# A change to a kernel

A Trainium2 kernel in Tile for eight cores. Each change is traced through the code before it is run; then its result is given, and at the end why.

## The inputs

From the reference program:

~~~python
kernel_name = 'mk_adj_resnorm_d2_adj_r2_045291'
_drawn_inputs = setup_float32
def setup_float32(seed: int=0):
    np.random.seed(seed)
    _w = jnp.asarray
    def _rec_inputs():
        import jax
        import jax.numpy as jnp
        _gk = jax.random.key(0)
        x = -8.776e-05 + 1 * jax.random.normal(jax.random.fold_in(_gk, 1), (10000, 128), jnp.float32)
        _a = jax.random.bernoulli(jax.random.fold_in(_gk, 2), 0.0002, (10000, 10000))
        _a = jnp.logical_or(_a, jnp.eye(10000, dtype=bool))
        _af = _a.astype(jnp.float32)
        _af = _af * jax.random.uniform(jax.random.fold_in(_gk, 3), (10000, 10000), jnp.float32, 0.05, 1)
        adj = _af
        return (x, adj)
    x, adj = _rec_inputs()
    def _L0_gnn_setup():
        import jax, jax.numpy as jnp
        import numpy as np
        N_USER = 10000
        N_ITEM = 10000
        HID = 128
        key = jax.random.key(0)
        k1, k2, k3, k4, k5, k6, k7 = jax.random.split(key, 7)
        scale = 1.0 / np.sqrt(HID)
        return {'user_feat': jax.random.normal(k1, (N_USER, HID), dtype=jnp.float32), 'item_feat': jax.random.normal(k2, (N_ITEM, HID), dtype=jnp.float32), 'adj': jax.random.uniform(k3, (N_USER, N_ITEM), dtype=jnp.float32), 'W_item': jax.random.uniform(k4, (HID, HID), dtype=jnp.float32, minval=-scale, maxval=scale), 'b_item': jax.random.uniform(k5, (HID,), dtype=jnp.float32, minval=-scale, maxval=scale), 'W_user': jax.random.uniform(k6, (HID, HID), dtype=jnp.float32, minval=-scale, maxval=scale), 'b_user': jax.random.uniform(k7, (HID,), dtype=jnp.float32, minval=-scale, maxval=scale)}
    _L0_gnn_all = _L0_gnn_setup()
    _L0_gnn_in = {k: v for k, v in _L0_gnn_all.items() if k in ('item_feat', 'W_item', 'b_item', 'W_user', 'b_user')}
    del _L0_gnn_all
    def _L1_gnn_setup():
        import jax, jax.numpy as jnp
        import numpy as np
        N = 4096
        F_IN = 128
        F_OUT = 128
        key = jax.random.key(0)
        k1, k2, k3 = jax.random.split(key, 3)
        H = jax.random.normal(k1, (N, F_IN), dtype=jnp.float32)
        A_tilde = jax.random.uniform(k2, (N, N), dtype=jnp.float32)
        limit = np.sqrt(6.0 / (F_IN + F_OUT)).astype(np.float32)
        W = jax.random.uniform(k3, (F_IN, F_OUT), dtype=jnp.float32, minval=-limit, maxval=limit)
        return {'H': H, 'A_tilde': A_tilde, 'W': W}
    _L1_gnn_all = _L1_gnn_setup()
    _L1_gnn_in = {k: v for k, v in _L1_gnn_all.items() if k in ('W',)}
    del _L1_gnn_all
    return {'x': x, 'adj': adj, 'L0_gnn_item_feat': _L0_gnn_in['item_feat'], 'L0_gnn_W_item': _L0_gnn_in['W_item'], 'L0_gnn_b_item': _L0_gnn_in['b_item'], 'L0_gnn_W_user': _L0_gnn_in['W_user'], 'L0_gnn_b_user': _L0_gnn_in['b_user'], 'L1_gnn_W': _L1_gnn_in['W']}
def setup_float32(seed=0):
    import zlib
    import numpy as np
    out = dict(_drawn_inputs(seed))
    spreads = {}
    factors = {}
    for name, (base, spread) in spreads.items():
        noise = np.random.default_rng([zlib.crc32(name.encode()), seed]).standard_normal(out[name].shape)
        drawn = base * np.exp(spread * noise) if base else spread * noise
        out[name] = jnp.asarray(drawn.astype(out[name].dtype))
    for name, factor in factors.items():
        out[name] = (out[name] * factor).astype(out[name].dtype)
    return out
def setup_inputs():
    return {k: jnp.asarray(v).astype(jnp.bfloat16) for k, v in setup_float32(0).items()}
~~~

## The kernel

This version passes the check below.

~~~python
import heapq
import concourse.bass as bass
from concourse import mybir
from concourse.masks import make_identity
BF, F32, U32 = mybir.dt.bfloat16, mybir.dt.float32, mybir.dt.uint32
ACTF = mybir.ActivationFunctionType
ALU = mybir.AluOpType
NT = 10
SLOTS = 42
DEPTH = 3
GROUPS = [list(range(8))]
def input_shard_spec():
    rows = (("core_a", "core_b", "hbm"), None)
    return {"x": rows, "adj": rows}
ORDER = (9, 0, 1, 2, 3, 4, 5, 6, 7, 8)
RELOAD = ((9, 5), (0, 5))
TILES = ORDER + tuple(t for t, _ in RELOAD)
HALVED = (1, 2, 3)
def _plan(slots=SLOTS, t0=8.7, f_end=16.9, a1=24.7, dt=7.75, mm=0.0664, y_lag=7.2, dvt=0.605):
    mms = lambda p: 8 if p < 9 else 7
    seq = [(i, p, h) for i in range(NT) for h in ((1, 2) if i in HALVED else (0,)) for p in range(10)]
    for i, (t, first) in enumerate(RELOAD):
        seq += [(NT + i, p, 0) for p in ORDER[first:]]
    dropped = {(t, p) for t, first in RELOAD for p in ORDER[first:]}
    nload = NT + len(RELOAD)
    arr = [t0, a1, a1 + dt + 1.0] + [None] * (nload - 3)
    clock = {"pe": 0.0, "dve": 0.0}
    tdone, have, l1end, y = {}, {}, [None] * NT, [None] * NT
    nfree, freed = slots, []
    ti = 0
    l1 = [0, 0]
    tr_at, w_at, chain = {}, {}, {}
    done2, order = set(), []
    while len(done2) < 100:
        eng = "pe" if clock["pe"] <= clock["dve"] else "dve"
        now = clock[eng]
        cands = []
        if eng == "dve":
            for t, (k, at) in chain.items():
                cands.append((at, 0, ("c", t, k)))
            if ti < len(seq):
                i, p, h = seq[ti]
                if arr[i] is not None and (h == 2 or nfree > 0 or freed):
                    at = arr[i] - (dt / 2 if h == 1 else 0)
                    if h != 2 and nfree == 0:
                        at = max(at, freed[0])
                    cands.append((at, 1, ("T", i, p, h)))
        else:
            for t, at in tr_at.items():
                cands.append((at, 0, ("tr", t)))
            for t, at in w_at.items():
                cands.append((at, 0, ("w", t)))
            i, p = l1
            t = ORDER[i] if i < NT else None
            if (t, p) in tdone:
                f = 0 if i else t0 + (f_end - t0) * (p + 1) / 10 + 2.2
                cands.append((max(f, tdone[t, p]), 1, ("l1", t, p)))
            best = None
            for t in ORDER:
                if l1end[t] is None:
                    continue
                for p in ORDER:
                    if (t, p) not in done2 and y[p] is not None and (t, p) in have:
                        k = (max(y[p], have[t, p], now), 2, ("l2", t, p))
                        if best is None or k[0] < best[0]:
                            best = k
            if best:
                cands.append(best)
        live = [c for c in cands if c[0] <= now + 1e-6]
        if not live:
            other = clock["dve" if eng == "pe" else "pe"]
            clock[eng] = min([c[0] for c in cands] + [max(other, now) + 0.05])
            continue
        _, _, op = min(live, key=lambda c: (c[1], c[0]))
        order.append(op)
        kind, t = op[0], op[1]
        if kind == "T":
            i, p, h = op[1:]
            t = TILES[i]
            if h != 2:
                if nfree > 0:
                    nfree -= 1
                else:
                    heapq.heappop(freed)
            clock[eng] = now + (0.34 if h else 0.74 if t == 9 else dvt)
            if h != 1:
                tdone[t, p] = have[t, p] = clock[eng] + 0.1
                if p == 9 and i + 3 < nload:
                    arr[i + 3] = max(arr[i + 2] + dt + 0.73, clock[eng] + 1.8 + dt)
            ti += 1
        elif kind == "c":
            if op[2] == 0:
                clock[eng] = now + 0.73
                chain[t] = (1, now + 0.73 + 0.65)
            else:
                del chain[t]
                clock[eng] = now + 0.53
                y[t] = now + 0.53 + y_lag + (0.6 if t == ORDER[0] else 0)
        elif kind == "tr":
            del tr_at[t]
            clock[eng] = now + 0.07
            w_at[t] = now + 0.5
        elif kind == "w":
            del w_at[t]
            clock[eng] = now + 0.27
            chain[t] = (0, now + 0.27 + 0.35)
        elif kind == "l1":
            clock[eng] = now + mms(op[2]) * mm
            if op[1:] in dropped:
                del have[op[1:]]
                heapq.heappush(freed, clock[eng] + 0.2)
            l1[1] += 1
            if op[2] == 9:
                l1[:] = [l1[0] + 1, 0]
                l1end[t] = clock[eng]
                tr_at[t] = clock[eng] + 0.45
        else:
            clock[eng] = now + mms(op[2]) * mm
            done2.add(op[1:])
            heapq.heappush(freed, clock[eng] + 0.2)
    cutoff = next(i for i, op in enumerate(order) if op[0] == "l2" and op[2] == ORDER[-1])
    rest = [op for op in order[cutoff:] if op[0] == "l2"]
    assert len(rest) == len(order) - cutoff
    rem = {}
    for op in rest:
        rem.setdefault(op[1], []).append(op)
    tiles, mixed = sorted(rem, key=lambda t: (len(rem[t]), t)), []
    if NT - 1 in tiles[-3:]:
        tiles.remove(NT - 1)
        tiles.insert(NT - 4, NT - 1)
    for k, t in enumerate(tiles):
        due = round((k + 1) * (len(rest) - 4) / len(tiles))
        while len(mixed) + len(rem[t]) < due:
            fillers = [u for u in tiles[k + 1:] if len(rem[u]) > 1]
            if not fillers:
                break
            busy = tiles[k - 1] % 3 if k and mixed[-1][1] == tiles[k - 1] else -1
            filler = max(fillers, key=lambda u: (u % 3 != busy, len(rem[u])))
            mixed.append(rem[filler].pop(0))
        mixed += rem[t]
    return order[:cutoff] + mixed
def _kts(p):
    if p < 9:
        return [(2 * h + cc, par, 4 * h + 2 * cc + par, 38 * h + 4 * p + 2 * cc + par)
                for h in range(2) for cc in range(2) for par in range(2)]
    return [(0, 0, 0, 36), (0, 1, 1, 37), (1, 0, 2, 74), (1, 1, 3, 75), (2, 0, 4, 76), (2, 1, 5, 77)]
def kernel(tc, ins, outs):
    nc = tc.nc
    x, adj, feat = ins["x"], ins["adj"], ins["L0_gnn_item_feat"]
    out = outs[0]
    order = _plan()
    with (
        tc.sbuf_pool(name="const", bufs=1) as cp,
        tc.sbuf_pool(name="raw", bufs=3) as rp,
        tc.sbuf_pool(name="pieces", bufs=SLOTS) as pp,
        tc.sbuf_pool(name="small", bufs=3) as sp,
        tc.psum_pool(name="acc2", bufs=1) as ps2,
        tc.psum_pool(name="acc1", bufs=2) as ps1,
        tc.psum_pool(name="epi", bufs=1) as pse,
        tc.psum_pool(name="epo", bufs=2) as pso,
    ):
        ident = cp.tile([128, 128], BF, name="ident")
        make_identity(nc, ident[:])
        zero = cp.tile([128, 512], BF, name="zero")
        nc.vector.memset(zero[:], 0.0)
        eps = cp.tile([128, 1], F32, name="eps")
        nc.vector.memset(eps[:], 1e-5)
        warm = cp.tile([128, 1], F32, name="warm")
        nc.scalar.activation(out=warm[:], in_=eps[:], func=ACTF.Sqrt)
        one_row = cp.tile([1, 128], BF, name="one_row")
        nc.vector.memset(one_row[:], 1.0)
        b_rows = cp.tile([1, 2, 128], BF, name="b_rows")
        biases = cp.tile([128, 2, 128], BF, name="biases")
        wi_n = cp.tile([128, 128], BF, name="wi_n")
        wu_n = cp.tile([128, 128], BF, name="wu_n")
        w1 = cp.tile([128, 128], BF, name="w1")
        xs = cp.tile([128, NT, 128], BF, name="xs")
        def load_params():
            g = nc.gpsimd
            g.memset(fleft[:], 0.0)
            g.memset(xs[96:128, 9, :], 0.0)
            for dst, src in short_x_parts():
                g.dma_start(out=dst, in_=src)
            g.dma_start(out=fleft[0::8, 0:128],
                        in_=bass.AP(feat, 1248 * 128, [[1250 * 128, 8], [128, 2], [1, 128]]))
            g.dma_start(out=fleft[0::8, 128:129], in_=ones16[:])
            g.memset(feats[:, :, 128:129], 1.0)
            nc.scalar.dma_start(out=b_rows[:, 0, :], in_=bass.AP(ins["L0_gnn_b_item"], 0, [[0, 1], [1, 128]]))
            nc.scalar.dma_start(out=b_rows[:, 1, :], in_=bass.AP(ins["L0_gnn_b_user"], 0, [[0, 1], [1, 128]]))
            nc.scalar.dma_start(out=wi_n[:], in_=ins["L0_gnn_W_item"][:, :])
            nc.scalar.dma_start(out=wu_n[:], in_=ins["L0_gnn_W_user"][:, :])
        def x_parts(lo, hi):
            for s in range(8):
                h, q = divmod(s, 4)
                yield (xs[16 * s:16 * s + 16, lo:hi, :],
                       bass.AP(x, (38 * h + 4 * lo + q) * 128, [[76 * 128, 16], [4 * 128, hi - lo], [1, 128]]))
        def short_x_parts():
            for s in range(6):
                row, step = (38 * (s // 2) + 36 + s % 2, 76) if s < 4 else (1216 + s - 4, 2)
                yield xs[16 * s:16 * s + 16, 9, :], bass.AP(x, row * 128, [[step * 128, 16], [1, 128]])
            yield xs[96:98, 9, :], x[1248:1250, :]
        def late_parts():
            yield from x_parts(2, 4)
            yield from x_parts(4, 9)
            yield w1[:], ins["L1_gnn_W"][:, :]
        feats = cp.tile([128, 78, 129], BF, name="feats")
        fleft = cp.tile([128, 129], BF, name="fleft")
        yt = [cp.tile([128, 8 if t < 9 else 6, 128], BF, name=f"yt{t}") for t in range(NT)]
        yleft = cp.tile([128, 128], BF, name="yleft")
        nc.gpsimd.memset(yleft[:], 0.0)
        ones16 = cp.tile([16, 1], BF, name="ones16")
        nc.vector.memset(ones16[:], 1.0)
        def after(op, gate):
            tc.add_manual_dep(op.ins, gate.ins.name,
                              mybir.DependencyInfo(mybir.DependencyClass.Sync, mybir.DependencyReason.DATA),
                              reason="placed by hand")
        bulk, held = [], {}
        def bulk_load(out, in_):
            d = nc.sync.dma_start(out=out, in_=in_)
            size = out.shape[0] * out.shape[1]
            ahead = size
            for prev, n in reversed(bulk):
                ahead += n
                if ahead > DEPTH * 128 * 2500:
                    after(d, prev)
                    held["by"] = prev
                    break
            bulk.append((d, size))
            return d
        gates, late = {}, late_parts()
        def load(i):
            t = TILES[i]
            raw = rp.tile([128, 4, 2500], BF, name="raw")
            for q in range(4):
                if t < 9 or q < 2:
                    row, step = 4 * t + q, 38
                elif q == 2:
                    row, step = 1216, 1
                else:
                    nc.vector.memset(raw[:, 3, :].bitcast(U32), 0)
                    for a in range(4):
                        nc.gpsimd.dma_start(out=raw[32 * a:32 * a + 2, 3, :],
                                          in_=bass.AP(adj, 1248 * 10000 + 2500 * a, [[10000, 2], [1, 2500]]))
                    continue
                src = bass.AP(adj, row * 10000, [[2500, 4], [step * 10000, 32], [1, 2500]])
                gates[i, q] = bulk_load(raw[:, q, :], src)
                if i >= 2:
                    part = next(late, None)
                    if part is not None:
                        after(nc.sync.dma_start(out=part[0], in_=part[1]), held["by"])
            return raw
        def load_feats():
            st = rp.tile([128, 78, 128], BF, name="raw")
            later = []
            for n, (lo, hi) in enumerate(((0, 8), (38, 46), (8, 16), (46, 54), (16, 24), (54, 62),
                                          (24, 32), (62, 70), (32, 38), (70, 76))):
                src = bass.AP(feat, lo * 128, [[1250 * 128, 8], [76 * 128, 16], [1, (hi - lo) * 128]])
                bulk_load(st[:, lo:hi, :].rearrange("p s k -> p (s k)"), src)
                if n < 6:
                    nc.scalar.copy(out=feats[:, lo:hi, 0:128], in_=st[:, lo:hi, :])
                else:
                    later.append((lo, hi))
            src = bass.AP(feat, 1216 * 128, [[1250 * 128, 8], [2 * 128, 16], [1, 2 * 128]])
            nc.sync.dma_start(out=st[:, 76:78, :].rearrange("p s k -> p (s k)"), in_=src)
            later.append((76, 78))
            return [(feats[:, lo:hi, 0:128], st[:, lo:hi, :]) for lo, hi in later]
        pieces, lefts = {}, {}
        def transposes(t, p, raw, part):
            rw = raw[:].rearrange("p q n -> p (q n)").bitcast(U32)
            rq = rw.rearrange("p (qh x) -> p qh x", qh=8)
            body = rq[:, :, 0:608].rearrange("p qh (d hc cc) -> p hc cc qh d", d=16, hc=2)
            def put(dst, c, n, src):
                o = dst[:].rearrange("p c m two -> p (c m two)").bitcast(U32).rearrange("p (c m) -> p c m", m=128)[:, c:c + n]
                if t < 9:
                    lo, hi = ((0, 4), (0, 2), (2, 4))[part]
                    nc.vector.transpose(out=o.rearrange("p c (hb q d) -> p c q d hb", hb=2, q=4)[:, :, lo:hi],
                                        in_=src(2 * lo, 2 * hi))
                else:
                    nc.vector.transpose(out=o[:, :, 0:64].rearrange("p c (hb q d) -> p c q d hb", hb=2, q=2), in_=src(0, 4))
                    nc.vector.transpose(out=o[:, :, 64:96].rearrange("p c (hb d) -> p c d hb", hb=2), in_=src(4, 6))
                    nc.vector.transpose(out=o[:, :, 96:128], in_=src(6, 8))
            if part != 2:
                pieces[t, p] = pp.tile([128, 4, 128, 2], BF, name="pc")
            pc = pieces[t, p]
            if p < 9:
                put(pc, 0, 4, lambda a, b: body[:, :, 2 * p:2 * p + 2, a:b])
                return
            put(pc, 0, 2, lambda a, b: body[:, :, 18, a:b])
            put(pc, 2, 1, lambda a, b: rq[:, a:b, 608:624])
            if part != 1:
                lsrc = raw[:].rearrange("p q (h x) -> p (q h) x", h=2)[:, :, 1248:1250].unsqueeze(3).broadcast_to([128, 8, 2, 8])
                ldst = pc[:, 3, 0:64, :].rearrange("p a b -> p (a b)")
                if t < 9:
                    nc.vector.transpose(out=ldst.rearrange("p (hb q d) -> p q d hb", hb=2, q=4), in_=lsrc)
                else:
                    nc.vector.transpose(out=ldst[:, 0:64].rearrange("p (hb q d) -> p q d hb", hb=2, q=2), in_=lsrc[:, 0:4])
                    nc.vector.transpose(out=ldst[:, 64:96].rearrange("p (hb d) -> p d hb", hb=2), in_=lsrc[:, 4:6])
                    nc.vector.transpose(out=ldst[:, 96:128], in_=lsrc[:, 6:8])
        acc2 = [ps2.tile([128, 512], F32, name=f"acc2_{b}") for b in range(3)]
        x1d = cp.tile([128, NT, 128], F32, name="x1d")
        deg = cp.tile([128, NT, 2], F32, name="deg")
        w3 = cp.tile([128, 3, 128], BF, name="w3")
        acc1, zt, xts, os_, chains = {}, {}, {}, {}, {}
        with tc.collective(replica_groups=GROUPS, shared_outs=[y[:] for y in yt] + [yleft[:]], sems=11) as cc:
            def mm1(t, p):
                if p == 0:
                    acc1[t] = ps1.tile([128, 129], F32, name="acc1")
                kts = _kts(p)
                for n, (c, par, _, f) in enumerate(kts):
                    nc.tensor.matmul(acc1[t][:], lhsT=pieces[t, p][:, c, :, par], rhs=feats[:, f, :],
                                     start=(p == 0 and n == 0), stop=False)
                if p == 9:
                    left = pieces[t, 9][:, 3, 0:64, :].rearrange("p a b -> p (a b)")
                    nc.tensor.matmul(acc1[t][:], lhsT=left, rhs=fleft[:], start=False, stop=True)
            def epi1_transpose(t):
                a = acc1[t]
                zb = sp.tile([128, 128], BF, name="zb")
                nc.scalar.copy(out=zb[:], in_=a[:, 0:128])
                rs = deg[:, t, 0:1]
                nc.scalar.copy(out=rs, in_=a[:, 128:129])
                bb = sp.tile([128, 128], BF, name="bb")
                nc.scalar.activation(out=bb[:], in_=biases[:, 0, :], func=ACTF.Copy, scale=rs)
                ztp = pse.tile([128, 128], BF, name="ztp")
                nc.tensor.transpose(ztp[:], zb[:], ident[:])
                z = sp.tile([128, 128], BF, name="zt")
                nc.scalar.copy(out=z[:], in_=ztp[:])
                nc.scalar.activation(out=deg[:, t, 1:2], in_=rs, func=ACTF.Copy, scale=1e-5)
                zt[t] = (z, bb)
            def epi1_user(t):
                xtp = pse.tile([128, 128], BF, name="ztp")
                nc.tensor.transpose(xtp[:], xs[:, t, :], ident[:])
                xt = sp.tile([128, 128], BF, name="xt")
                nc.scalar.copy(out=xt[:], in_=xtp[:])
                xts[t] = xt[:]
            def epi1_rest(t):
                z, bb = zt[t]
                n = 128 if t < 9 else 98
                o = pso.tile([128, 128], F32, name="o")
                nc.tensor.matmul(o[:], lhsT=ident[:], rhs=biases[:, 1, :], start=True, stop=False)
                nc.tensor.matmul(o[:], lhsT=xts[t], rhs=w3[:, 1, :], start=False, stop=False)
                nc.tensor.matmul(o[:], lhsT=ident[:], rhs=bb[:], start=False, stop=False)
                nc.tensor.matmul(o[:], lhsT=z[:], rhs=w3[:, 0, :], start=False, stop=True)
                os_[t] = (o, n)
            def chain(t):
                o, n = os_[t]
                v = sp.tile([128, 128], F32, name="v")
                nc.vector.scalar_tensor_tensor(out=v[:n], in0=o[:n], scalar=0.0, in1=xs[:n, t, :], op0=ALU.max, op1=ALU.add)
                st = sp.tile([128, nc.vector.BN_STATS_DIM], F32, name="st")
                nc.vector.bn_stats(out=st[:n], in_=v[:n])
                mv = sp.tile([128, nc.vector.BN_AGGR_DIM], F32, name="mv")
                nc.vector.bn_aggr(out=mv[:n], in_=st[:n])
                sd = sp.tile([128, 1], F32, name="sd")
                nc.scalar.activation(out=sd[:n], in_=mv[:n, 1:2], func=ACTF.Sqrt, scale=deg[:n, t, 0:1], bias=deg[:n, t, 1:2])
                yield
                r2 = sp.tile([128, 2], F32, name="r2")
                nc.vector.reciprocal(out=r2[:n, 0:1], in_=sd[:n])
                yb = cp.tile([128, 128], BF, name="send", bufs=4)
                nc.vector.tensor_scalar(out=yb[:n], in0=v[:n], scalar1=mv[:n, 0:1], scalar2=r2[:n, 0:1],
                                        op0=ALU.subtract, op1=ALU.mult)
                nc.vector.tensor_tensor(out=r2[:n, 1:2], in0=r2[:n, 0:1], in1=deg[:n, t, 0:1], op=ALU.mult)
                ns = 8 if t < 9 else 6
                inc = cc.remote_dma_broadcast_einops(
                    yt[t][:], yb[0:16 * ns], remote_sem=cc.sems[t],
                    repeat="R (s d) k -> S (R d) s k", sizes=dict(s=ns, d=16))
                cc.wait_inc(cc.sems[t], inc, acquire=[yt[t][:]])
                if t == 9:
                    inc = cc.remote_dma_broadcast_einops(
                        yleft[0::8], yb[96:98], remote_sem=cc.sems[10], repeat="R p k -> S (R p) k")
                    cc.wait_inc(cc.sems[10], inc, acquire=[yleft[:]])
                nc.gpsimd.tensor_scalar(out=x1d[:n, t, :], in0=v[:n], scalar1=mv[:n, 0:1], scalar2=r2[:n, 1:2],
                                        op0=ALU.subtract, op1=ALU.mult)
                yield
            def mm2(t, p):
                n = 128 if t < 9 else 98
                a = acc2[t % 3][:, (t // 3) * 128:(t // 3) * 128 + n]
                for c, par, ys, _ in _kts(p):
                    nc.tensor.matmul(a, lhsT=yt[p][:, ys, :], rhs=pieces[t, p][:, c, 0:n, par],
                                     start=False, stop=False, skip_group_check=True)
                if p == 9:
                    left = pieces[t, 9][:, 3, 0:64, :].rearrange("p a b -> p (a b)")
                    nc.tensor.matmul(a, lhsT=yleft[:], rhs=left[:, 0:n], start=False, stop=True, skip_group_check=True)
            def warm_up(n, gate=None):
                for i in range(n):
                    m = nc.tensor.matmul(acc2[i % 3][:], lhsT=zero[:, 0:128], rhs=zero[:], start=False, stop=False, skip_group_check=True)
                    if gate is not None and i == 0:
                        after(m, gate)
            def w_transposes():
                tp = pse.tile([128, 3, 128], BF, name="ztp")
                for i, src in enumerate((wi_n[:], wu_n[:], xs[:, ORDER[0], :])):
                    nc.tensor.transpose(tp[:, i, :], src, ident[:])
                nc.vector.tensor_copy(out=w3[:], in_=tp[:])
                for i in range(2):
                    o = pso.tile([128, 128], F32, name="o")
                    nc.tensor.matmul(o[:], lhsT=one_row[:], rhs=b_rows[:, i, :], start=True, stop=True)
                    nc.vector.tensor_copy(out=biases[:, i, :], in_=o[:])
                xts[ORDER[0]] = w3[:, 2, :]
            raws = {}
            def transpose_op(i, p, part):
                transposes(TILES[i], p, raws[i], part)
                if p == 9 and part != 1 and i + 3 < NT + len(RELOAD):
                    raws[i + 3] = load(i + 3)
            left2 = {t: 10 for t in range(NT)}
            last_send = max(i for i, op in enumerate(order) if op[0] == "c")
            with tc.manual_schedule(engines={mybir.EngineType.PE, mybir.EngineType.DVE, mybir.EngineType.SP}):
                raws[0] = load(0)
                load_params()
                feat_copies = load_feats()
                raws[1] = load(1)
                for dst, src in x_parts(0, 2):
                    after(nc.gpsimd.dma_start(out=dst, in_=src), gates[1, 0])
                raws[2] = load(2)
                for b in range(3):
                    nc.tensor.matmul(acc2[b][:], lhsT=zero[:, 0:128], rhs=zero[:], start=True, stop=False, skip_group_check=True)
                warm_up(8, gates[0, 1])
                for op in order[:last_send + 1]:
                    kind, t = op[:2]
                    if kind == "T":
                        transpose_op(*op[1:])
                        if op[1:3] == (0, 9):
                            for dst, src in feat_copies:
                                nc.vector.tensor_copy(out=dst, in_=src)
                    elif kind == "l1":
                        mm1(t, op[2])
                        if op[2] == (8 if t == ORDER[1] else 4) and t != ORDER[0]:
                            epi1_user(t)
                        if op[1:] == (ORDER[0], 8):
                            w_transposes()
                    elif kind == "tr":
                        epi1_transpose(t)
                    elif kind == "w":
                        epi1_rest(t)
                        if t in ORDER[:3]:
                            warm_up((20, 2, 5)[ORDER.index(t)])
                    elif kind == "c":
                        if op[2] == 0:
                            chains[t] = chain(t)
                        next(chains[t])
                    else:
                        mm2(t, op[2])
                        left2[t] -= 1
        outk, pos = {}, 0
        flat = feats[:].rearrange("p s k -> p (s k)")
        for t in range(NT):
            n = 8 if t < 9 else 6
            outk[t] = flat[:, pos:pos + n * 128].rearrange("p (s k) -> p s k", k=128)
            pos += n * 128
        obs = rp.tile([128, NT, 128], BF, name="raw")
        outl = cp.tile([16, 128], BF, name="outl")
        with tc.collective(replica_groups=GROUPS, shared_outs=[feats[:], outl[:]], sems=11) as cc:
            def epi2(t):
                a2 = sp.tile([128, 128], BF, name="zb")
                nc.scalar.copy(out=a2[:], in_=acc2[t % 3][:, (t // 3) * 128:(t // 3) * 128 + 128])
                yield
                n = 128 if t < 9 else 98
                o = pso.tile([128, 128], F32, name="o")
                nc.tensor.matmul(o[:], lhsT=a2[:], rhs=w1[:], start=True, stop=True)
                u = sp.tile([128, 128], F32, name="v")
                nc.vector.scalar_tensor_tensor(out=u[:n], in0=o[:n], scalar=0.0, in1=x1d[:n, t, :], op0=ALU.max, op1=ALU.add)
                st = sp.tile([128, nc.vector.BN_STATS_DIM], F32, name="st")
                nc.vector.bn_stats(out=st[:n], in_=u[:n])
                mv = sp.tile([128, nc.vector.BN_AGGR_DIM], F32, name="mv")
                nc.vector.bn_aggr(out=mv[:n], in_=st[:n])
                yield
                r = sp.tile([128, 2], F32, name="r2")
                nc.scalar.activation(out=r[:n, 0:1], in_=mv[:n, 1:2], func=ACTF.Sqrt, bias=deg[:n, t, 1:2])
                nc.vector.reciprocal(out=r[:n, 1:2], in_=r[:n, 0:1])
                ob = obs[:, t, :]
                nc.vector.tensor_scalar(out=ob[:n], in0=u[:n], scalar1=mv[:n, 0:1], scalar2=r[:n, 1:2],
                                        op0=ALU.subtract, op1=ALU.mult)
                ns = 8 if t < 9 else 6
                inc = cc.remote_dma_broadcast_einops(
                    outk[t], ob[0:16 * ns], remote_sem=cc.sems[t],
                    repeat="R (s d) k -> S (R d) s k", sizes=dict(s=ns, d=16))
                cc.wait_inc(cc.sems[t], inc, acquire=[outk[t]])
                if t == 9:
                    inc = cc.remote_dma_broadcast_einops(
                        outl[:], ob[96:98], remote_sem=cc.sems[10], repeat="R p k -> S (R p) k")
                    cc.wait_inc(cc.sems[10], inc, acquire=[outl[:]])
                store(t)
                yield
            def store(t):
                if t == 9:
                    nc.sync.dma_start(out=bass.AP(out, 1248 * 128, [[1250 * 128, 8], [128, 2], [1, 128]]), in_=outl[:])
                    nc.sync.dma_start(out=bass.AP(out, 1216 * 128, [[1250 * 128, 8], [2 * 128, 16], [1, 256]]),
                                      in_=outk[t][:, 4:6, :].rearrange("p s k -> p (s k)"))
                w = 4 if t < 9 else 2
                nc.sync.dma_start(out=bass.AP(out, 4 * t * 128, [[1250 * 128, 8], [38 * 128, 32], [1, w * 128]]),
                                  in_=outk[t][:, 0:2 * w, :].rearrange("p (h s) k -> p h (s k)", h=2))
            with tc.manual_schedule(engines={mybir.EngineType.PE, mybir.EngineType.DVE, mybir.EngineType.Activation}):
                active = []
                def advance():
                    for a in list(active):
                        a[1] += 1
                        if a[1] >= a[2][0]:
                            a[2].pop(0)
                            next(a[0])
                            if not a[2]:
                                active.remove(a)
                for op in order[last_send + 1:]:
                    if op[0] == "T":
                        transpose_op(*op[1:])
                        continue
                    t, p = op[1:]
                    mm2(t, p)
                    left2[t] -= 1
                    if left2[t] == 0:
                        g = epi2(t)
                        next(g)
                        advance()
                        active.append([g, 0, [1, 4]])
                    else:
                        advance()
                for a in active:
                    if len(a[2]) == 2:
                        next(a[0])
                for a in active:
                    next(a[0])
~~~

## The check

Each version is built for the chip and then run in the instruction-level simulator with its race detector on. The run must end, and the outputs must be finite and agree with the reference within bounds. A version can fail by a data race, a semaphore race, a deadlock, NaN or inf, wrong values, a read of memory that it has not written, or a refusal by the build. The simulator fills memory that was never written with NaN and refuses most reads of bytes that still belong to an earlier tile. Tile gives a tile its slot at its first write; tiles of one tag take their slots in the order in which the code first writes them, while other ready work may be reordered; a deadlock over slots is found when the kernel is built.

## Change 1, to the kernel above

~~~diff
--- before.py
+++ after.py
@@ -134,8 +134,8 @@
             fillers = [u for u in tiles[k + 1:] if len(rem[u]) > 1]
             if not fillers:
                 break
-            busy = tiles[k - 1] % 3 if k and mixed[-1][1] == tiles[k - 1] else -1
-            filler = max(fillers, key=lambda u: (u % 3 != busy, len(rem[u])))
+            busy = (k - 1) % 3 if k and mixed[-1][1] == tiles[k - 1] else -1
+            filler = max(fillers, key=lambda u: (tiles.index(u) % 3 != busy, len(rem[u])))
             mixed.append(rem[filler].pop(0))
         mixed += rem[t]
     return order[:cutoff] + mixed
@@ -199,10 +199,6 @@
                 row, step = (38 * (s // 2) + 36 + s % 2, 76) if s < 4 else (1216 + s - 4, 2)
                 yield xs[16 * s:16 * s + 16, 9, :], bass.AP(x, row * 128, [[step * 128, 16], [1, 128]])
             yield xs[96:98, 9, :], x[1248:1250, :]
-        def late_parts():
-            yield from x_parts(2, 4)
-            yield from x_parts(4, 9)
-            yield w1[:], ins["L1_gnn_W"][:, :]
         feats = cp.tile([128, 78, 129], BF, name="feats")
         fleft = cp.tile([128, 129], BF, name="fleft")
         yt = [cp.tile([128, 8 if t < 9 else 6, 128], BF, name=f"yt{t}") for t in range(NT)]
@@ -227,6 +223,9 @@
                     break
             bulk.append((d, size))
             return d
+        def late_parts():
+            yield from x_parts(1, 9)
+            yield w1[:], ins["L1_gnn_W"][:, :]
         gates, late = {}, late_parts()
         def load(i):
             t = TILES[i]
@@ -237,17 +236,23 @@
                 elif q == 2:
                     row, step = 1216, 1
                 else:
-                    nc.vector.memset(raw[:, 3, :].bitcast(U32), 0)
+                    if i == 0:
+                        nc.vector.memset(raw[:, 3, :].bitcast(U32), 0)
                     for a in range(4):
+                        if i:
+                            bulk_load(raw[32 * a + 2:32 * a + 32, 3, :],
+                                      bass.AP(adj, 2500 * a, [[10000, 30], [1, 2500]]))
                         nc.gpsimd.dma_start(out=raw[32 * a:32 * a + 2, 3, :],
                                           in_=bass.AP(adj, 1248 * 10000 + 2500 * a, [[10000, 2], [1, 2500]]))
                     continue
                 src = bass.AP(adj, row * 10000, [[2500, 4], [step * 10000, 32], [1, 2500]])
                 gates[i, q] = bulk_load(raw[:, q, :], src)
-                if i >= 2:
+                if i >= 1:
                     part = next(late, None)
                     if part is not None:
-                        after(nc.sync.dma_start(out=part[0], in_=part[1]), held["by"])
+                        d = nc.sync.dma_start(out=part[0], in_=part[1])
+                        if "by" in held:
+                            after(d, held["by"])
             return raw
         def load_feats():
             st = rp.tile([128, 78, 128], BF, name="raw")
@@ -296,9 +301,19 @@
                     nc.vector.transpose(out=ldst[:, 0:64].rearrange("p (hb q d) -> p q d hb", hb=2, q=2), in_=lsrc[:, 0:4])
                     nc.vector.transpose(out=ldst[:, 64:96].rearrange("p (hb d) -> p d hb", hb=2), in_=lsrc[:, 4:6])
                     nc.vector.transpose(out=ldst[:, 96:128], in_=lsrc[:, 6:8])
+        finish = {}
+        for op in order:
+            if op[0] == "l2":
+                finish.pop(op[1], None)
+                finish[op[1]] = True
+        place = {t: divmod(k, 3)[::-1] for k, t in enumerate(finish)}
+        def acc2_of(t, n=128):
+            bank, col = place[t]
+            return acc2[bank][:, 128 * col:128 * col + n]
         acc2 = [ps2.tile([128, 512], F32, name=f"acc2_{b}") for b in range(3)]
         x1d = cp.tile([128, NT, 128], F32, name="x1d")
         deg = cp.tile([128, NT, 2], F32, name="deg")
+        uts = cp.tile([128, 7, 128], BF, name="uts")
         w3 = cp.tile([128, 3, 128], BF, name="w3")
         acc1, zt, xts, os_, chains = {}, {}, {}, {}, {}
         with tc.collective(replica_groups=GROUPS, shared_outs=[y[:] for y in yt] + [yleft[:]], sems=11) as cc:
@@ -332,12 +347,32 @@
                 xt = sp.tile([128, 128], BF, name="xt")
                 nc.scalar.copy(out=xt[:], in_=xtp[:])
                 xts[t] = xt[:]
+            def users():
+                tp = pse.tile([128, 7, 128], BF, name="ztp")
+                for k in range(7):
+                    nc.tensor.transpose(tp[:, k, :], xs[:, k + 2, :], ident[:])
+                yield
+                xt = cp.tile([128, 7, 128], BF, name="xt8")
+                nc.scalar.copy(out=xt[:], in_=tp[:])
+                yield
+                os8 = [pso.tile([128, 4, 128], F32, name="o") for _ in range(2)]
+                for k in range(7):
+                    o = os8[k // 4][:, k % 4]
+                    nc.tensor.matmul(o, lhsT=ident[:], rhs=biases[:, 1, :], start=True, stop=False)
+                    nc.tensor.matmul(o, lhsT=xt[:, k, :], rhs=w3[:, 1, :], start=False, stop=True)
+                yield
+                for k in range(2):
+                    nc.scalar.copy(out=uts[:, 4 * k:4 * k + 4 - k], in_=os8[k][:, 0:4 - k])
+                yield
             def epi1_rest(t):
                 z, bb = zt[t]
                 n = 128 if t < 9 else 98
                 o = pso.tile([128, 128], F32, name="o")
-                nc.tensor.matmul(o[:], lhsT=ident[:], rhs=biases[:, 1, :], start=True, stop=False)
-                nc.tensor.matmul(o[:], lhsT=xts[t], rhs=w3[:, 1, :], start=False, stop=False)
+                if t in xts:
+                    nc.tensor.matmul(o[:], lhsT=ident[:], rhs=biases[:, 1, :], start=True, stop=False)
+                    nc.tensor.matmul(o[:], lhsT=xts[t], rhs=w3[:, 1, :], start=False, stop=False)
+                else:
+                    nc.tensor.matmul(o[:], lhsT=ident[:], rhs=uts[:, t - 2, :], start=True, stop=False)
                 nc.tensor.matmul(o[:], lhsT=ident[:], rhs=bb[:], start=False, stop=False)
                 nc.tensor.matmul(o[:], lhsT=z[:], rhs=w3[:, 0, :], start=False, stop=True)
                 os_[t] = (o, n)
@@ -372,7 +407,7 @@
                 yield
             def mm2(t, p):
                 n = 128 if t < 9 else 98
-                a = acc2[t % 3][:, (t // 3) * 128:(t // 3) * 128 + n]
+                a = acc2_of(t, n)
                 for c, par, ys, _ in _kts(p):
                     nc.tensor.matmul(a, lhsT=yt[p][:, ys, :], rhs=pieces[t, p][:, c, 0:n, par],
                                      start=False, stop=False, skip_group_check=True)
@@ -400,13 +435,14 @@
                 if p == 9 and part != 1 and i + 3 < NT + len(RELOAD):
                     raws[i + 3] = load(i + 3)
             left2 = {t: 10 for t in range(NT)}
+            us = users()
             last_send = max(i for i, op in enumerate(order) if op[0] == "c")
             with tc.manual_schedule(engines={mybir.EngineType.PE, mybir.EngineType.DVE, mybir.EngineType.SP}):
                 raws[0] = load(0)
                 load_params()
                 feat_copies = load_feats()
                 raws[1] = load(1)
-                for dst, src in x_parts(0, 2):
+                for dst, src in x_parts(0, 1):
                     after(nc.gpsimd.dma_start(out=dst, in_=src), gates[1, 0])
                 raws[2] = load(2)
                 for b in range(3):
@@ -420,9 +456,9 @@
                             for dst, src in feat_copies:
                                 nc.vector.tensor_copy(out=dst, in_=src)
                     elif kind == "l1":
+                        if t in ORDER[1:3] and op[2] == 8:
+                            epi1_user(t)
                         mm1(t, op[2])
-                        if op[2] == (8 if t == ORDER[1] else 4) and t != ORDER[0]:
-                            epi1_user(t)
                         if op[1:] == (ORDER[0], 8):
                             w_transposes()
                     elif kind == "tr":
@@ -430,11 +466,15 @@
                     elif kind == "w":
                         epi1_rest(t)
                         if t in ORDER[:3]:
-                            warm_up((20, 2, 5)[ORDER.index(t)])
+                            warm_up((20, 0, 0)[ORDER.index(t)])
+                        if t in ORDER[1:3]:
+                            next(us)
                     elif kind == "c":
                         if op[2] == 0:
                             chains[t] = chain(t)
                         next(chains[t])
+                        if t in ORDER[1:3] and op[2] == 0:
+                            next(us)
                     else:
                         mm2(t, op[2])
                         left2[t] -= 1
@@ -449,7 +489,7 @@
         with tc.collective(replica_groups=GROUPS, shared_outs=[feats[:], outl[:]], sems=11) as cc:
             def epi2(t):
                 a2 = sp.tile([128, 128], BF, name="zb")
-                nc.scalar.copy(out=a2[:], in_=acc2[t % 3][:, (t // 3) * 128:(t // 3) * 128 + 128])
+                nc.scalar.copy(out=a2[:], in_=acc2_of(t))
                 yield
                 n = 128 if t < 9 else 98
                 o = pso.tile([128, 128], F32, name="o")
~~~

### Trace

1. The hunks.
 - `_plan`: `busy` and `filler` now use a position in `tiles` instead of the tile number.
 - `late_parts` moves and yields `x_parts(1, 9)` plus `w1`.
 - `load`: the memset of `raw[:, 3, :]` stays only for i == 0. The reload fills partitions 32a+2..32a+31 by four SP DMAs. Late parts start at i >= 1.
 - `place`/`acc2_of` choose the bank and column of `acc2`.
 - New `uts` (const) and `users()` (tag "ztp", "xt8", two "o" tiles). `epi1_rest` has two branches.
 - `epi1_user` runs for tiles 0 and 1 only, before `mm1`. The warm-ups become 0, and `next(us)` is called in "w" and "c".

2. `_plan`. Only the tail after `cutoff` changes. `cutoff` is the first l2 with p == 8, so no tile has finished before it, and all ten appear in `tiles`. Fillers need `len(rem[u]) > 1`, so a filler never takes a tile's last op, and the finishing order equals `tiles`. Every remaining op is still emitted once, since `mixed` draws from `rem`. The assert that only l2 ops remain looks at the unchanged part, so no piece allocation moves.

3. `place`. `divmod(k, 3)[::-1]` gives k=0 → (0,0), k=4 → (1,1), k=9 → (0,3). The last block ends at 128·3+128 = 512 fp32, exactly one 2 KiB bank. Ten keys, ten distinct pairs. `mm2` and `epi2` both use `acc2_of`, so writer and reader agree. Tile 9 writes 98 columns, and its `epi2` reads 128. The other 30 were written by the opening zero matmul with `start=True` over the whole bank. Could ScalarE's read of a bank meet TensorE's write of another tile there? Both access the same `acc2` tile, and Tile orders two engines on one bank of a tensor.

4. Late parts. `x_parts(1, 9)` gives 8 DMAs, s = 0..7. load(1) has t=0, with four q trips: s = 0..3. load(2): s = 4..7. load(3): `w1` at q=0, then `None`. Column 0 comes from `x_parts(0, 1)` on gpsimd, column 9 from `short_x_parts`. Columns 0..9 are all covered, with no overlap. Is `held["by"]` set in load(1)? After three bulks of 320000, the feature loads of 131072 push `ahead` past 960000, so yes; the guard covers the other case. The dependency always points to an earlier DMA.

5. Reload of tile 9 (i=10). Partitions 32a, 32a+1 by gpsimd and 32a+2..32a+31 by SP cover all 128 for a = 0..3, disjointly. The source has 30 local rows at step 10000 and column offset 2500a, inside the 1250-row shard. Do these foreign values reach a result? In `put`, rows r >= 2 of q=3 land in columns 96+r >= 98, as do those of `lsrc[:, 6:8]`. Reloaded pieces are read only by `mm2`, with `0:n`, n = 98, in both the main and the `left` matmul. `mm1` of tile 9 uses the i=0 pieces, whose filler is zero. The removed memset carried only a write to the same bytes.

6. Counting `next(us)`: w(0), c(0,0), w(1), c(1,0) make four calls, against four yields; no StopIteration. `uts` is filled by the fourth. Is w(2) later in the list? c(1,0) is ready about 0.62 after w(1) starts, with the highest DVE priority, while tile 2 needs ten l1 steps of about 0.53, and its raw data arrives later. So the write precedes the read in code.

7. Contents of `users`. Phase 1 transposes `xs[:, 2..8]` into `tp`, 7·256 = 1792 B, one bank. Phase 2 copies it to `xt8`. Phase 3 writes slices k%4 of two 2048 B tiles. The Trainium skill's PSUM page says that a `first_mm` clears bits over the whole bank × quadrants, which would break an open group. Here each slice's start and stop matmuls are adjacent, so only closed groups lose bits; their data stays. Phase 4: k=0 copies slots 0..3 to `uts[0:4]`, k=1 copies 0..2 to `uts[4:7]`. `epi1_rest` reads `uts[:, t-2]` for t = 2..8; tiles 9, 0, 1 are in `xts` through `w_transposes` and `epi1_user`. The identity matmul adds bias + x·W, now rounded once to bf16: a small difference beside the other bf16 operands.

8. Slots of "o", bufs=2. At w(1) `epi1_rest(1)` holds one slot until `chain(1)` reads `o`. `os8[0]` takes the slot of tile 0, released at c(0,0). `os8[1]` needs tile 1's slot or that of `os8[0]`, each with a reader that comes later in code. Does this lock? PE stands at `os8[1]`, and for tile 1's slot DVE must reach c(1,0). Its earlier ops are transposes needing piece slots: by then about i=3, at most 40 of 42, and ten dropped pieces are free as well. None waits for later PE work. Nor does the code shape itself forbid it: `raws[2] = load(2)` already asks a fourth "raw" slot of three before the transposes that free it are written. The two `os8` tiles are then released by ScalarE, which takes no part in the PE order, before w(2).

9. "ztp", bufs=1. `tp` at w(0) is copied at c(0,0). The next user is `epi1_user(1)` at l1(1,8), at least several steps later. PE at w(0) waits for xs parts s = 4..7, which sit on SP behind load(2). That load waits for raw slots freed by T(0,·) or the feature copies on DVE, none of which needs w(0). No cycle.

10. SBUF in bytes per partition, small tiles rounded up to 32: const before ≈ 53888; raw 3·20000 = 60000; pieces 42·2048 = 86016; small ≈ 4992. Sum 204896. Added: `uts` 1792 + `xt8` 1792 = 3584, giving 208480. The skill's limit is about 208 KiB, so about 4,400 remain. PSUM stays at 3+2+1+2 = 8 banks.

11. `warm_up(0)` issues nothing, so no wait disappears with it except idle work. Every new operand is legal: PSUM is read by ScalarE, bf16 feeds TensorE, and DMA touches only SBUF and DRAM.

12. No fault was followed to an end. The riskiest new access is `os8[1]`'s first write, waiting on a reader later in code; it closes because DVE reaches `chain(1)` without later PE work. The next risk is the SBUF margin of about 4.4 KB. The forecast is a pass.

Verdict before the run: it passes the check (chance of passing: 84 in 100).

### Result

The version passed the check.

## Why change 1 passed

A near version read memory that it had not written, or went out of bounds:

~~~text
concourse.bass_interp.WorkerFailure: Worker process crashed during simulation: 1 (exit code 1), 2 (exit code 1), 3 (exit code 1), 4 (exit code 1), 5 (exit code 1), 6 (exit code 1), 7 (exit code 1), 8 (exit code 1)
Worker 1 raised RuntimeError: Attempt to read data for sbuf tensor uts_158 (id: 33) accessed memory that's uninitialized
(The other workers' errors are in this exception's `raised`, and on stderr.)
~~~

From that version to this one (the hunks that bear on the fault; one other is left out):

~~~diff
--- before.py
+++ after.py
@@ -310,5 +314,5 @@
         x1d = cp.tile([128, NT, 128], F32, name="x1d")
         deg = cp.tile([128, NT, 2], F32, name="deg")
-        uts = cp.tile([128, 8, 128], BF, name="uts")
+        uts = cp.tile([128, 7, 128], BF, name="uts")
         w3 = cp.tile([128, 3, 128], BF, name="w3")
         acc1, zt, xts, os_, chains = {}, {}, {}, {}, {}
@@ -345,13 +349,13 @@
                 xts[t] = xt[:]
             def users():
-                tp = pse.tile([128, 8, 128], BF, name="ztp")
-                for k in range(8):
-                    nc.tensor.transpose(tp[:, k, :], xs[:, k + 1, :], ident[:])
-                yield
-                xt = cp.tile([128, 8, 128], BF, name="xt8")
+                tp = pse.tile([128, 7, 128], BF, name="ztp")
+                for k in range(7):
+                    nc.tensor.transpose(tp[:, k, :], xs[:, k + 2, :], ident[:])
+                yield
+                xt = cp.tile([128, 7, 128], BF, name="xt8")
                 nc.scalar.copy(out=xt[:], in_=tp[:])
                 yield
                 os8 = [pso.tile([128, 4, 128], F32, name="o") for _ in range(2)]
-                for k in range(8):
+                for k in range(7):
                     o = os8[k // 4][:, k % 4]
                     nc.tensor.matmul(o, lhsT=ident[:], rhs=biases[:, 1, :], start=True, stop=False)
@@ -359,5 +363,5 @@
                 yield
                 for k in range(2):
-                    nc.scalar.copy(out=uts[:, 4 * k:4 * k + 4], in_=os8[k][:])
+                    nc.scalar.copy(out=uts[:, 4 * k:4 * k + 4 - k], in_=os8[k][:, 0:4 - k])
                 yield
             def epi1_rest(t):
@@ -369,5 +373,5 @@
                     nc.tensor.matmul(o[:], lhsT=xts[t], rhs=w3[:, 1, :], start=False, stop=False)
                 else:
-                    nc.tensor.matmul(o[:], lhsT=ident[:], rhs=uts[:, t - 1, :], start=True, stop=False)
+                    nc.tensor.matmul(o[:], lhsT=ident[:], rhs=uts[:, t - 2, :], start=True, stop=False)
                 nc.tensor.matmul(o[:], lhsT=ident[:], rhs=bb[:], start=False, stop=False)
                 nc.tensor.matmul(o[:], lhsT=z[:], rhs=w3[:, 0, :], start=False, stop=True)
@@ -453,5 +457,5 @@
                                 nc.vector.tensor_copy(out=dst, in_=src)
                     elif kind == "l1":
-                        if op[1:] == (ORDER[1], 8):
+                        if t in ORDER[1:3] and op[2] == 8:
                             epi1_user(t)
                         mm1(t, op[2])
~~~

The easiest break is a read of `uts` before `users()` fills it. Only the fourth `next(us)` copies into `uts`. The calls come at w(0), c(0,0), w(1) and c(1,0), and in a "w" op `epi1_rest(t)` stands before `next(us)`. So at w(1) `uts` is still unwritten.

The passing version keeps tile 1 off that buffer: `if t in ORDER[1:3] and op[2] == 8` calls `epi1_user` for tiles 0 and 1, which puts both into `xts`. With `w_transposes` covering tile 9, the first reader of `uts[:, t - 2, :]` is tile 2, after c(1,0).

The near version made user rows for tiles 1 to 8 and called `epi1_user` only for `(ORDER[1], 8)`, tile 0. At w(1), tile 1 was missing from `xts` and took the else branch, reading `uts[:, t - 1, :]`, slot 0, two calls before its copy. The message names the `uts` tensor and says uninitialized memory; it names no instruction, but the else branch of `epi1_rest` is the only reader of `uts`, and tile 1 is the first tile to take it. The deciding rule is the stated check: a matmul's read of never-written memory, as here, is refused.

On a chip. No chip run of this version is shown, and a pass in the simulator leaves that open.

The trace in hindsight. Step 6, with step 7's list of tiles held in `xts`, decided it: four calls, `uts` written at c(1,0), first read by tile 2.

Step 5 is false where it says reloaded pieces are read by `mm2` "in both the main and the `left` matmul" and brings in `lsrc[:, 6:8]`. The reload of tile 9 covers `ORDER[5:]`, p = 4 to 8; the left-over path needs p = 9, whose piece comes from i = 0. The conclusion about columns from 98 on still holds. Step 1 is inexact where it says that the warm-ups become 0: in `(20, 0, 0)` the one after tile 9 stays at 20, and only those after tiles 0 and 1 go.

Step 10's sums recount to 208480, leaving about 4,400 bytes. The pass settles for the build and simulator the slot doubt of step 8 and the space doubt; step 6's order rested on `_plan`'s time estimates.

To carry over. When per-tile work is batched into a buffer filled by a generator in stages, count the calls and find the first tile that reads the buffer in code order. Tiles reached before the last stage need their own source.
